# A change to a kernel

A Trainium2 kernel in raw Bass. Each change is traced through the code before it is run; then its result is given, and at the end why.

## The kernel

This version passes the check below. Parts that the changes do not touch are left out, as marked.

~~~python
import concourse.bass as bass
from concourse import mybir
from contextlib import ExitStack
F32 = mybir.dt.float32
BF16 = mybir.dt.bfloat16
F32R = mybir.dt.float32r
I32 = mybir.dt.int32
U32 = mybir.dt.uint32
ALU = mybir.AluOpType
ACT = mybir.ActivationFunctionType
AX = mybir.AxisListType
P = 128
# ... lines 13 to 15 left out
GROUP = 4
PARTS = 3
HALF = 4
# ... lines 19 to 30 left out
        self.sem = ctx.enter_context(nc.semaphore(name))
        self.per, self.unit, self.ahead = per, unit, ahead
        self.extra = 0 if first is None else first - per
    def at(self, b, k):
        extra = 0 if isinstance(b, int) and b == 0 else self.extra
        return b * (self.per * self.unit) + (k + self.ahead + extra) * self.unit
    def raised_by(self, instruction):
        return instruction.then_inc(self.sem, self.unit)
class Steps:
    def __init__(self, eng):
        self.settle = eng.drain
    def done(self, instruction):
# ... lines 43 to 64 stand in the diff
    return SAMPLES - gathered_slots(b)
def tops(b):
# ... lines 67 to 69 left out
def exists(b, ahead, graphs, in_loop):
    return in_loop or b + ahead < graphs
def build_graph_layers(nc, x, adj, w0, b0, w1, b1, a1, w2, a2, watt, w3a, b3a, w3b, b3b, out):
    B, N, C = x.shape
    T = N // P
    PAIRS = T // 2
# ... lines 76 to 78 left out
    TOP = tops(1)
# ... lines 80 to 84 left out
    with ExitStack() as ctx:
        def sb(name, shape, dt=F32):
            return ctx.enter_context(nc.sbuf_tensor(name, shape, dt))
        def ps(name, shape, dt=F32):
            return ctx.enter_context(nc.psum_tensor(name, shape, dt))
        def signal(name, per, unit=1, ahead=0, first=None):
            return Signal(ctx, nc, name, per, unit, ahead, first)
        ident = sb("ident", [P, P])
        ident_bf = sb("ident_bf", [P, P], BF16)
# ... lines 94 to 97 left out
        w0_sb = sb("w0_sb", [P, 2, P])
# ... lines 99 to 112 left out
        adj_in = sb("adj_in", [P, 2, N], I32)
        adj_bf = sb("adj_bf", [P, 2, N], BF16)
# ... lines 115 to 121 stand in the diff
        top_keys = sb("top_keys", [P, 2, TOP])
# ... lines 123 to 129 stand in the diff
        row_f = sb("row_f", [P, 2, GATHERED])
        rows = sb("rows", [P, T, GATHERED], U32)
# ... lines 132 to 136 left out
        pooled = sb("pooled", [P, T, C])
        xs = [sb(f"xs{i}", [P, T, C]) for i in range(2)]
        xt = sb("xt", [P, N])
        row_gain = sb("row_gain", [P, N])
        queries = row_gain
        work = sb("work", [P, 3, N])
# ... lines 143 to 149 stand in the diff
        bias_rest = work[0:PARTS, 2, 0:4 * P].rearrange("p (b a c) -> p b a c", b=4, a=1)
        bias_part = work[0:PARTS, 2, 4 * P:6 * P].bitcast(BF16).rearrange("p (b a c) -> p b a c", b=4, a=1)
# ... lines 152 to 156 left out
        iso_row = work[0:1, 2, :]
# ... lines 158 to 166 left out
        col_gap = sb("col_gap", [P, T])
        col_gain = sb("col_gain", [P, T])
# ... lines 169 to 183 stand in the diff
        low, high = big[:, 0:N], big[:, N:2 * N]
        low_t = low.rearrange("p (t c) -> p t c", t=T)
        high_t = high.rearrange("p (t c) -> p t c", t=T)
        heads = big[:, :].rearrange("p (t c) -> p t c", t=T)
        side_t = side[:, :].rearrange("p (t c) -> p t c", t=T)
        halves = [slice(0, 512), slice(512, 1024)]
# ... lines 190 to 202 left out
        x_loaded = [signal(f"x_loaded{i}", 1, 8) for i in range(2)]
        out_stored = signal("out_stored", 1, 16, ahead=1)
        adj_converted = signal("adj_converted", T)
# ... lines 206 to 210 left out
        rows_ready = signal("rows_ready", PAIRS)
# ... lines 212 to 215 left out
        rows_pooled = signal("rows_pooled", T)
        pooled_turned = signal("pooled_turned", 2)
        pooled_t_ready = signal("pooled_t_ready", 2)
        x_turned = signal("x_turned", 8)
        xt_ready = signal("xt_ready", 8)
# ... lines 221 to 229 stand in the diff
        row_psum = signal("row_psum", 2)
        shifts_ready = signal("shifts_ready", 2)
# ... lines 232 to 244 left out
        xw_ready = signal("xw_ready", 4)
# ... lines 246 to 251 left out
        att_heads = signal("att_heads", 4)
        att_tanh = signal("att_tanh", 4, ahead=1)
# ... lines 254 to 266 left out
        def _(sp):
            def load_adj(b, t, freed=None, count=None):
                source = adj_tiles[b, t]
                if freed is not None:
                    sp.wait_ge(freed.sem, count)
                    sp.sem_inc(loads_begun, 1)
                adj_loaded[t % 2].raised_by(sp.dma_start(adj_in[:, t % 2, :], source))
            def load_next(b, t):
                load_adj(b, t, adj_converted, adj_converted.at(b, t - 1))
            def load_x(b, slot):
                if not (isinstance(b, int) and b < 2):
                    sp.wait_ge(out_stored.sem, out_stored.at(b - 1, 0))
                sp.dma_start(xs[slot][:, :, :], x_tiles[b]).then_inc(x_loaded[slot].sem, 16)
# ... lines 280 to 290 stand in the diff
                    elif t < 2 and exists(b, 1, B, in_loop):
                        load_adj(b, t, adj_converted, adj_converted.at(b + 1, T - 1 + t))
                    else:
                        load_adj(b, t, adj_narrowed, adj_narrowed.at(b, t - 1))
# ... lines 295 to 303 stand in the diff
                load_adj(0, t)
            load_x(0, 0)
            for dst, src in loads:
                with nc.allow_non_contiguous_dma(reason="small weights"):
# ... lines 308 to 314 stand in the diff
                graph(two * 2 + 1, 1, True)
            for b in range(LOOPED, B):
                graph(b, b % 2, False)
            sp.wait_ge(out_stored.sem, out_stored.at(B, 0))
        @block.gpsimd
        def _(pool):
            nc.gpsimd.memset(ident[:, :], 0.0).then_inc(consts, 1)
# ... lines 322 to 335 left out
            steps = (count_through, 1), (count_rest, -1)
# ... lines 337 to 339 left out
            for k, (table, step) in enumerate(steps):
                nc.gpsimd.affine_select(out=table[:, :], in_=table[:, :], compare_op=ALU.is_gt, fill=0.0, base=0,
                                        pattern=[[step, P]], channel_multiplier=-step).then_inc(counting, 1)
            pool.wait_ge(counting, 4)
            for k, (table, step) in enumerate(steps):
                nc.gpsimd.affine_select(out=table[:, :], in_=table[:, :], compare_op=ALU.not_equal, fill=1.0, base=0,
                                        pattern=[[step, P]], channel_multiplier=-step).then_inc(consts, 1)
            def gather(b, t):
                if t % 2 == 0:
                    pool.wait_ge(rows_ready.sem, rows_ready.at(b, t // 2 + 1))
                if t >= RING:
                    pool.wait_ge(rows_pooled.sem, rows_pooled.at(b, t - RING + 1))
                elif not (isinstance(b, int) and b == 0):
                    before = max(range(t, T, RING))
                    pool.wait_ge(rows_pooled.sem, rows_pooled.at(b, before + 1 - T))
# ... lines 355 to 365 left out
        def _(act):
            def convert(b, slot, pair, graph, place):
                for t in (2 * pair, 2 * pair + 1):
                    act.wait_ge(adj_loaded[t % 2].sem, adj_loaded[t % 2].at(graph, place + 1))
                    adj_converted.raised_by(nc.scalar.activation(
                        adj_bf[:, t % 2, :], adj_in[:, t % 2, :], ACT.Copy,
                        accum_out=degree[slot][:, t:t + 1]))
            def narrow(b, t, place):
                act.wait_ge(adj_loaded[t % 2].sem, adj_loaded[t % 2].at(b, place + t // 2 + 1))
# ... lines 375 to 381 left out
            def take_count(b, h, j):
                act.wait_ge(count_psum.sem, count_psum.at(b, T * h + j + 1))
                if j == 0 and not (isinstance(b, int) and b == 0):
                    act.wait_ge(hot_ready.sem, hot_ready.at(b, (h - 1) * PICKED * CHUNKS))
                count_taken.raised_by(nc.scalar.copy(running[h][:, j, :], spare[:, :]))
            def feed(b, slot, layer, part, in_loop):
# ... lines 388 to 412 stand in the diff
                    act.wait_ge(xw_psum.sem, xw_psum.at(b, 2 * step + h + 1))
                    xw_ready.raised_by(nc.scalar.copy(values[:, tiles, 0:C], src[:, tiles, :]))
            def gat(b, slot, layer, in_loop):
# ... lines 416 to 428 left out
                for t in range(T):
                    if t % HALF == 0:
                        act.wait_ge(z_psum.sem, z_psum.at(b, 2 * l + t // HALF + 1))
                    last = nc.scalar.activation(values[:, t, 0:C], high_t[:, t, :], ACT.Copy,
                                                scale=values[:, t, C:C + 1])
# ... lines 434 to 438 left out
                for t in range(T):
# ... lines 440 to 442 left out
                    last = nc.scalar.activation(exp_part[:, t, :], heads[:, t, 0:C], ACT.Exp,
                                                scale=recip[:, t:t + 1])
                    if t % 4 == 3:
# ... lines 446 to 464 stand in the diff
                for t in range(T + 2):
                    if t < T:
# ... lines 467 to 474 left out
                    if t >= 2:
                        act.wait_ge(att_turned.sem, att_turned.at(b, t - 1))
                        att_t_ready.raised_by(nc.scalar.copy(probs_t[:, :, (t - 2) * P:(t - 1) * P], side_t))
# ... lines 478 to 496 stand in the diff
                    take_turned(b, b, t)
            act.wait_ge(consts, N_CONST)
            att_tanh.raised_by(nc.scalar.copy(ident_bf[:, :], ident[:, :]))
            nc.scalar.mul(ident_masked[:, :], ident[:, :], MASKED)
            nc.scalar.copy(group_key[:, :], group_key_i).then_inc(setup_done, 1)
# ... lines 502 to 509 left out
            nc.scalar.mul(neg_score_bias[:, 1:2], side[:, 256:257], 0.0).then_inc(setup_done, 1)
# ... lines 511 to 515 left out
            for j in range(T):
                take_count(0, 0, j)
# ... lines 518 to 527 stand in the diff
            for b in range(LOOPED, B):
                graph(b, b % 2, False)
        @block.tensor
        def _(pe):
            def turn_adj(b, slot, t):
                pe.wait_ge(adj_converted.sem, adj_converted.at(b, t + 1))
                if not (isinstance(b, int) and b == 0 and t == 0):
                    pe.wait_ge(adj_t_ready.sem, adj_t_ready.at(b, t))
                for j in range(T):
                    last = nc.tensor.transpose(turn[:, j, :], adj_bf[:, t % 2, j * P:(j + 1) * P], ident_bf[:, :])
                adj_turned.raised_by(last)
            def pack(b, slot, pair):
                if not (isinstance(b, int) and b == 0 and pair == 0):
                    pe.wait_ge(packed_read.sem, packed_read.at(b, pair))
                for t in (2 * pair, 2 * pair + 1):
                    pe.wait_ge(adj_t_ready.sem, adj_t_ready.at(b, t + 1))
                    for j in range(T):
                        last = nc.tensor.matmul(packed[:, t % 2, j * GP:(j + 1) * GP],
                                                adj_t[slot][:, j, t * P:(t + 1) * P], pack_w[:, :],
                                                start=True, stop=True)
                packed_ready.raised_by(last)
            def spare_counted(b, h):
                pe.wait_ge(count_taken.sem, count_taken.at(b, T * h + T))
            def spare_maxed(b, q):
                pe.wait_ge(pick_maxed.sem, pick_maxed.at(b, q + 1))
            def spare_turned(b, t):
                pe.wait_ge(adj_t_ready.sem, adj_t_ready.at(b, t + 1))
            def count(b, slot, h, j):
                if j:
                    pe.wait_ge(count_taken.sem, count_taken.at(b, T * h + j))
                    nc.tensor.matmul(spare[:, :], count_rest[:, :], adj_t[slot][:, j - 1, halves[h]], start=False,
                                     stop=False, skip_group_check=True)
                count_psum.raised_by(nc.tensor.matmul(spare[:, :], count_through[:, :], adj_t[slot][:, j, halves[h]],
                                                      start=(j == 0), stop=(j == T - 1), skip_group_check=True))
# ... lines 562 to 578 left out
            def feed(b, slot, layer, in_loop):
                ahead, pair = FEED[layer]
                if exists(b, ahead, B, in_loop):
                    feed_pair(b + ahead, (slot + ahead) % 2, pair)
            def add_bias(dst, i):
                for h in range(2):
                    nc.tensor.matmul(dst[:, HALF * h:HALF * h + HALF, :], ones_bf[:, :],
                                     bias_parts[:, i, :, :].to_broadcast([PARTS, HALF, P]),
                                     start=True, stop=False, skip_group_check=True)
            def project(dst, w, tiles, biased):
                for t in tiles:
                    last = nc.tensor.matmul(dst[:, t, :], xt[:, t * P:(t + 1) * P], w, start=not biased,
# ... lines 591 to 603 stand in the diff
                turn_x(b, slot, layer)
                for h in range(2):
                    pe.wait_ge(xt_ready.sem, xt_ready.at(b, 2 * layer + h + 1))
# ... lines 607 to 623 left out
                pe.wait_ge(col_row_read.sem, col_row_read.at(b, layer))
                if l == 0:
# ... lines 626 to 639 stand in the diff
                    if t == HALF:
                        pe.wait_ge(z_ready.sem, z_ready.at(b, layer))
                    nc.tensor.matmul(heads[:, t, 0:C + 1], iso_row[:, t * P:(t + 1) * P], value_sum[:, :],
                                     start=(t % 2 == 0), stop=False, skip_group_check=True)
                for j in range(T):
                    pe.wait_ge(gat_probs.sem, gat_probs.at(b, l * T + j + 1))
                    for t in range(T):
                        last = nc.tensor.matmul(heads[:, t, 0:C + 1], probs_t[:, j, t * P:(t + 1) * P],
                                                values[:, j, :], start=False, stop=(j == T - 1),
                                                skip_group_check=True)
                        if j == T - 1 and t % 2 == 1:
# ... lines 651 to 696 stand in the diff
                for h in range(2):
                    pe.wait_ge(xt_ready.sem, xt_ready.at(b, 6 + h + 1))
                    last = nc.tensor.matmul(high[:, halves[h]], watt_sb[:, :], xt[:, halves[h]], start=True,
# ... lines 700 to 705 left out
                pe.wait_ge(xw_ready.sem, xw_ready.at(b, 2))
# ... lines 707 to 711 left out
                for t in range(T + 2):
                    if t < T:
# ... lines 714 to 719 left out
                        for half in halves:
                            last = nc.tensor.matmul((low, high)[t % 2][:, half], ident_masked[:, :],
                                                    adj_less_1[:, t % 2, half], start=False, stop=True,
                                                    skip_group_check=True)
# ... lines 724 to 736 left out
                    if t in ATTENTION_PICKS and exists(b, 1, B, in_loop):
                        spare_maxed(b + 1, ATTENTION_PICKS[t] - 1)
                        pick(b + 1, ATTENTION_PICKS[t])
                att_heads.raised_by(first_step(0, range(4, T)))
# ... lines 741 to 772 stand in the diff
                feed_pair(0, 0, pair)
            pe.wait_ge(weights, WEIGHTS_IN)
# ... lines 775 to 798 left out
            for q in range(2 * PICKED_FIRST):
# ... lines 800 to 802 left out
                if q in FIRST_FEEDS:
                    spare_maxed(0, q)
                    feed_pair(1, 1, FIRST_FEEDS[q])
                    spare_turned(1, 2 * FIRST_FEEDS[q] + 1)
# ... lines 807 to 812 stand in the diff
            for b in range(LOOPED, B):
                graph(b, b % 2, False)
        @block.vector
        def _(dve):
            steps = Steps(dve)
            done, settle, link = steps.done, steps.settle, steps.link
# ... lines 819 to 830 left out
            def find_keys(b, slot, pair):
                two = slice(2 * pair, 2 * pair + 2)
                dve.wait_ge(packed_ready.sem, packed_ready.at(b, pair + 1))
# ... lines 834 to 844 left out
            def find_members(b, slot, pair):
# ... lines 846 to 868 left out
                if pair == PAIRS - 1:
                    dve.wait_ge(rows_ready.sem, rows_ready.at(b, PAIRS))
                    link(nc.vector.tensor_scalar(row_base[:, :], row_base[:, :], float(N), None, ALU.add))
            def pool_tile(b, slot, t):
# ... lines 873 to 875 left out
                if t == 0 and not (isinstance(b, int) and b == 0):
                    dve.wait_ge(pooled_turned.sem, pooled_turned.at(b, 0))
# ... lines 878 to 882 left out
            def side_work(b, slot, place, in_loop):
                stages = {"keys": find_keys, "members": find_members, "pool": pool_tile}
                for stage, ahead, i in SIDE[place]:
                    if exists(b, ahead, B, in_loop):
                        stages[stage](b + ahead, (slot + ahead) % 2, i)
            def split_x(b, slot):
                dve.wait_ge(x_loaded[slot].sem, x_loaded[slot].at(b, 2 - slot))
                if not (isinstance(b, int) and b == 0):
                    dve.wait_ge(hot_used.sem, hot_used.at(b, 0))
                link(nc.vector.tensor_copy(x_parts[0][:, :, :], xs[slot][:, :, :]))
                x_split.raised_by(nc.vector.tensor_tensor(x_parts[1][:, :, :], xs[slot][:, :, :],
                                                          x_parts[0][:, :, :].bitcast(F32), ALU.subtract))
            def make_hot(b, q):
                h, s = divmod(q, picked_slots(b))
                per = T // CHUNKS
                for c in range(CHUNKS):
                    dve.wait_ge(count_taken.sem, count_taken.at(b, T * h + per * (c + 1)))
                    if q or not (isinstance(b, int) and b == 0):
                        dve.wait_ge(hot_used.sem, hot_used.at(b, CHUNKS * (q - 1) + c + 1))
                    hot_ready.raised_by(nc.vector.tensor_scalar(
                        hot[c][:, :, :], running[h][:, per * c:per * (c + 1), :],
                        float(2 * (gathered_slots(b) + s) + 1), None, ALU.is_equal))
            def max_pick(b, q):
                h, s = divmod(q, picked_slots(b))
                settle()
                dve.wait_ge(hot_used.sem, hot_used.at(b, CHUNKS * (q + 1)))
                if s == 0:
                    pick_maxed.raised_by(nc.vector.tensor_copy(best_t[:, halves[h]], spare[:, :]))
# ... lines 911 to 920 stand in the diff
                settle()
                link(nc.vector.tensor_scalar(spread[:, :], moments[:, :, 1], EPS, None, ALU.add))
                link(nc.vector.tensor_scalar(guess[:, :], spread[:, :].bitcast(I32), 1, None,
# ... lines 924 to 926 left out
                for _ in range(3):
                    link(nc.vector.tensor_tensor(error[:, :], rstd[:, :], rstd[:, :], ALU.mult))
                    link(nc.vector.scalar_tensor_tensor(out=error[:, :], in0=error[:, :], scalar=-0.5,
# ... lines 930 to 950 stand in the diff
                col_row_read.raised_by(nc.vector.tensor_reduce(top_score[:, 1:2], high, AX.X, ALU.max))
                dve.wait_ge(row_psum.sem, row_psum.at(b, layer))
# ... lines 953 to 965 left out
                dve.wait_ge(row_gain_ready.sem, row_gain_ready.at(b, layer))
                for j in range(T):
# ... lines 968 to 976 stand in the diff
                    gat_recip.raised_by(nc.vector.reciprocal(recip[:, t:t + 2], heads[:, t:t + 2, C]))
                for h in range(2):
                    tiles = slice(4 * h, 4 * h + 4)
# ... lines 980 to 983 left out
                    link(nc.vector.scalar_tensor_tensor(out=xs[slot][:, tiles, :], in0=exp_part[:, tiles, :],
                                                        scalar=1.0, in1=xs[slot][:, tiles, :],
# ... lines 986 to 1010 stand in the diff
                        dve.wait_ge(logits_psum.sem, logits_psum.at(b, t + 1))
                        row_max.raised_by(nc.vector.tensor_reduce(neg_max[:, t:t + 1], (low, high)[t % 2], AX.X,
                                                                  ALU.max, negate=True))
                    if t >= 1:
# ... lines 1015 to 1018 left out
                        diag_ready.raised_by(nc.vector.tensor_scalar(
                            recip_diag[:, (t + 1) % 2, :], ident[:, :], recip[:, t - 1:t], None, ALU.mult))
# ... lines 1021 to 1045 stand in the diff
            for pair in range(2):
                find_keys(0, 0, pair)
                find_members(0, 0, pair)
# ... lines 1049 to 1072 left out
            for q in range(1, 2 * PICKED_FIRST + 1):
                if q < 2 * PICKED_FIRST:
                    make_hot(0, q)
# ... lines 1076 to 1088 stand in the diff
            for b in range(LOOPED, B):
                graph(b, b % 2, False)
# ... lines 1091 to 1107 left out
~~~

## The check

Each version is built for the chip and then run in the instruction-level simulator with its race detector on. The run must end, and the outputs must be finite and agree with the reference within bounds. A version can fail by a data race, a semaphore race, a deadlock, NaN or inf, wrong values, a read of memory that it has not written, or a refusal by the build. The simulator fills memory that was never written with NaN and refuses most reads of bytes that still belong to an earlier tile.

## Change 1, to the kernel above

~~~diff
--- before.py
+++ after.py
@@ -43,22 +43,24 @@
         pass
     def link(self, instruction):
         self.settle()
-FIRST_TILES = 12
+FIRST_TILES = 14
 FIRST_POOL = {3: 0, 7: 1, 11: 2, 15: 3, 19: 4, 23: 5}
-FIRST_LISTS = 16
-FIRST_FEEDS = {13: 0, 17: 1}
-ATTENTION_PICKS = {2: 4, 4: 5, 6: 6}
-FEED_PLACE = {0: 0, 1: 1, 2: 2, 3: 7}
+FIRST_LISTS = {13: (0, 0), 14: (1, 0), 17: (0, 1), 20: (1, 1)}
+FIRST_FEEDS = {11: 0, 15: 1, 19: 2}
+ATTENTION_PICKS = {1: 3, 2: 4, 3: 5, 4: 6, 5: 7, 6: 8}
 FEED = {0: (1, 2), 1: (1, 3), 2: (2, 0), 3: (2, 1)}
-SIDE = {"layer 0": [("keys", 1, 1)],
-        "gat 1": [("members", 1, 1)],
-        "gat 1 heads": [("keys", 1, 2), ("pool", 1, 0)],
+FEED_PLACE = {1: 0, 2: 1, 3: 6, 0: 7}
+SIDE = {"gat 1": [],
+        "gat 1 heads": [("pool", 1, 0), ("keys", 1, 2)],
         "gat 2": [("members", 1, 2)],
         "gat 2 heads": [("keys", 1, 3), ("pool", 1, 1)],
         "attention": [("members", 1, 3), ("pool", 1, 2)],
-        "steps": [("pool", 1, 3), ("keys", 2, 0), ("members", 2, 0), ("pool", 1, 4)],
-        "last step": [("pool", 1, 5)],
-        "end": [("pool", 1, 6), ("pool", 1, 7)]}
+        "tile 1": [("pool", 1, 3)],
+        "tile 4": [("pool", 1, 4)],
+        "tile 7": [("pool", 1, 5)],
+        "steps": [("keys", 2, 0), ("members", 2, 0), ("pool", 1, 6)],
+        "last step": [("pool", 1, 7)],
+        "end": [("keys", 2, 1), ("members", 2, 1)]}
 def gathered_slots(b):
     return GATHERED_FIRST if isinstance(b, int) and b == 0 else GATHERED
 def picked_slots(b):
@@ -115,7 +117,7 @@
         adj_less_1 = sb("adj_less_1", [P, 2, N], BF16)
         adj_t = [sb(f"adj_t{i}", [P, T, N], BF16) for i in range(2)]
         degree = [sb(f"degree{i}", [P, T]) for i in range(2)]
-        isolated = [sb(f"isolated{i}", [P, T]) for i in range(2)]
+        isolated = [sb(f"isolated{i}", [P, T], BF16) for i in range(2)]
         connected = [sb(f"connected{i}", [P, T]) for i in range(2)]
         pool_floor = [sb(f"pool_floor{i}", [P, T]) for i in range(2)]
         keys = sb("keys", [P, 2, G])
@@ -123,7 +125,7 @@
         top_int = sb("top_int", [P, 2, TOP], I32)
         top_base = sb("top_base", [P, 2, TOP], I32)
         top_bit = sb("top_bit", [P, GROUP, 2, TOP], I32)
-        members = sb("members", [P, 2, GROUP, TOP])
+        members = keys[:, :, 0:GROUP * TOP].rearrange("p i (g k) -> p i g k", g=GROUP)
         top_members = sb("top_members", [P, 2, TOP])
         missing = sb("missing", [P, 2, GATHERED])
         row_base = sb("row_base", [P, 1])
@@ -143,7 +145,7 @@
         relu_part = work[:, 0, :].rearrange("p (t c) -> p t c", t=T)
         exp_part = work[:, 1, :].rearrange("p (t c) -> p t c", t=T)
         probs_t = sb("probs_t", [P, T, N])
-        pooled_t = probs_t[:, 0, :]
+        pooled_t = row_gain
         bias_in = work[0:PARTS, 1, P:P + 4 * P].rearrange("p (b a c) -> p b a c", b=4, a=1)
         gat_w = [probs_t[:, 0, 0:P], gat_w1[:, :]]
         gat_wt = [gat_wt0[:, :], probs_t[:, 0, P:2 * P]]
@@ -169,15 +171,12 @@
         recip = sb("recip", [P, T])
         neg_max = sb("neg_max", [P, T])
         row_sum = sb("row_sum", [P, T])
-        stats = sb("stats", [P, T, 6])
-        moments = sb("moments", [P, T, 2])
-        rstd = sb("rstd", [P, T])
-        spread = sb("spread", [P, T])
-        guess = sb("guess", [P, T], I32)
-        error = sb("error", [P, T])
-        offset = sb("offset", [P, T])
+        sums = [tuple(sb(f"{name}{i}", [P, T] + more, dt) for name, more, dt in (
+            ("stats", [6], F32), ("moments", [2], F32), ("rstd", [], F32), ("spread", [], F32), ("guess", [], I32),
+            ("error", [], F32), ("offset", [], F32))) for i in range(2)]
         spare = ps("spare", [P, 512])
         turn = spare[:, :].bitcast(BF16).rearrange("p (j n) -> p j n", j=T)
+        iso_turn = spare[0:1, :].bitcast(BF16)
         packed = ps("packed", [P, 2, G])
         big = ps("big", [P, 4 * 512])
         side = ps("side", [P, N])
@@ -221,9 +220,12 @@
         sage_psum = signal("sage_psum", 2)
         iso_turned = signal("iso_turned", 1)
         iso_ready = signal("iso_ready", 1)
-        norm_scale = signal("norm_scale", 4)
-        x_normed = signal("x_normed", 4, ahead=1)
-        x_normed2 = signal("x_normed2", 4)
+        norm_scale = signal("norm_scale", 3)
+        x_normed = signal("x_normed", 3)
+        x_normed2 = signal("x_normed2", 3)
+        last_scale = signal("last_scale", 1)
+        last_normed = signal("last_normed", 1)
+        last_normed2 = signal("last_normed2", 1)
         cols_psum = signal("cols_psum", 2)
         col_row_psum = signal("col_row_psum", 2)
         col_row_read = signal("col_row_read", 2)
@@ -280,11 +282,9 @@
             def graph(b, slot, in_loop):
                 if exists(b, 1, B, in_loop):
                     load_x(b + 1, 1 - slot)
-                    for t in range(6, T):
-                        load_next(b + 1, t)
                 if exists(b, 2, B, in_loop):
                     for t in range(2):
-                        load_next(b + 2, t)
+                        load_adj(b + 2, t, adj_converted, adj_converted.at(b + 1, T - 1 + t))
                 for t in range(T):
                     if t < 2 and exists(b, 2, B, in_loop):
                         load_adj(b, t, adj_converted, adj_converted.at(b + 2, t + 1))
@@ -295,9 +295,9 @@
                 if exists(b, 2, B, in_loop):
                     for t in range(2, 4):
                         load_adj(b + 2, t, adj_narrowed, adj_narrowed.at(b, t + 5))
-                    for t in range(4, 6):
+                    for t in range(4, T):
                         load_next(b + 2, t)
-                sp.wait_ge(x_normed2.sem, x_normed2.at(b, 4))
+                sp.wait_ge(last_normed2.sem, last_normed2.at(b, 1))
                 out_stored.raised_by(sp.dma_start(out_tiles[b], xs[slot][:, :, :]))
             sp.sem_inc(out_stored.sem, out_stored.unit)
             for t in range(2):
@@ -308,7 +308,7 @@
                     sp.dma_start(dst, src).then_inc(weights, 16)
             for t in range(2, T):
                 load_next(0, t)
-            for t in range(6):
+            for t in range(T):
                 load_next(1, t)
             with sp.Fori(0, LOOPED // 2) as two:
                 graph(two * 2, 0, True)
@@ -388,25 +388,28 @@
                 ahead, pair = FEED[layer]
                 if exists(b, ahead, B, in_loop):
                     if part == 0:
-                        convert(b + ahead, (slot + ahead) % 2, pair, b, FEED_PLACE[layer])
+                        convert(b + ahead, (slot + ahead) % 2, pair, b - 1 if layer == 0 else b, FEED_PLACE[layer])
                     else:
                         for t in (2 * pair, 2 * pair + 1):
                             take_turned(b + ahead, (slot + ahead) % 2, t)
             def take_xt(b, layer):
-                if layer == 0 and not (isinstance(b, int) and b == 0):
-                    act.wait_ge(x_normed.sem, x_normed.at(b, 0))
+                if layer == 1 and not (isinstance(b, int) and b == 0):
+                    act.wait_ge(last_normed.sem, last_normed.at(b, 0))
+                src = side if layer == 0 else low
                 for h in range(2):
                     act.wait_ge(x_turned.sem, x_turned.at(b, 2 * layer + h + 1))
-                    xt_ready.raised_by(nc.scalar.activation(xt[:, halves[h]], low[:, halves[h]], ACT.Copy,
+                    xt_ready.raised_by(nc.scalar.activation(xt[:, halves[h]], src[:, halves[h]], ACT.Copy,
                                                             accum_out=x_sum[:, h:h + 1]))
             def norm_half(b, slot, layer):
-                act.wait_ge(norm_scale.sem, norm_scale.at(b, layer + 1))
+                rstd, offset = sums[layer == 3][2], sums[layer == 3][6]
+                scale = last_scale if layer == 3 else norm_scale
+                act.wait_ge(scale.sem, scale.at(b, 1 if layer == 3 else layer + 1))
                 for t in range(T // 2, T):
                     if layer == 3 and t == T - 1:
-                        act.wait_ge(x_normed.sem, x_normed.at(b, 4))
+                        act.wait_ge(last_normed.sem, last_normed.at(b, 1))
                     last = nc.scalar.activation(xs[slot][:, t, :], xs[slot][:, t, :], ACT.Identity,
                                                 scale=rstd[:, t:t + 1], bias=offset[:, t:t + 1])
-                x_normed2.raised_by(last)
+                (last_normed2 if layer == 3 else x_normed2).raised_by(last)
             def take_xw(b, step, src):
                 for h in range(2):
                     tiles = slice(HALF * h, HALF * h + HALF)
@@ -446,19 +449,17 @@
                         elu_ready.raised_by(last)
                 feed(b, slot, layer, 1, in_loop)
                 norm_half(b, slot, layer)
-            def graph(b, slot, in_loop):
+            def sage(b):
                 take_xt(b, 0)
                 act.wait_ge(iso_turned.sem, iso_turned.at(b, 1))
-                iso_ready.raised_by(nc.scalar.copy(iso_row[:, :], side[0:1, :]))
-                feed(b, slot, 0, 0, in_loop)
-                feed(b, slot, 0, 1, in_loop)
-                norm_half(b, slot, 0)
+                iso_ready.raised_by(nc.scalar.copy(iso_row[:, :], iso_turn))
+            def graph(b, slot, in_loop):
                 gat(b, slot, 1, in_loop)
                 gat(b, slot, 2, in_loop)
                 take_xt(b, 3)
                 act.wait_ge(q_psum.sem, q_psum.at(b, 1))
                 q_ready.raised_by(nc.scalar.mul(queries[:, :], high, float(C) ** -0.5))
-                place = 3 if exists(b, 2, B, in_loop) else 2 if exists(b, 1, B, in_loop) else -2
+                place = 2 if exists(b, 2, B, in_loop) else 1 if exists(b, 1, B, in_loop) else -3
                 for t in range(2):
                     narrow(b, t, place)
                 take_xw(b, 0, low_t)
@@ -478,19 +479,26 @@
                 for h in range(2):
                     act.wait_ge(att_heads.sem, att_heads.at(b, h + 1))
                     att_tanh.raised_by(nc.scalar.activation(xt[:, halves[h]], low[:, halves[h]], ACT.Tanh))
+                feed(b, slot, 3, 0, in_loop)
+                feed(b, slot, 3, 1, in_loop)
                 take_xw(b, 1, high_t)
-                feed(b, slot, 3, 0, in_loop)
+                if exists(b, 1, B, in_loop):
+                    sage(b + 1)
+                if exists(b, 2, B, in_loop):
+                    feed(b + 1, 1 - slot, 0, 0, in_loop)
+                    feed(b + 1, 1 - slot, 0, 1, in_loop)
                 act.wait_ge(att_tanh.sem, att_tanh.at(b, 2))
                 act.wait_ge(xw_ready.sem, xw_ready.at(b, 4))
                 for h in range(2):
                     tiles = slice(HALF * h, HALF * h + HALF)
+                    if exists(b, 2, B, in_loop):
+                        for j in range(HALF * h, HALF * h + HALF):
+                            take_count(b + 2, 0, j)
+                    if h == 1 and exists(b, 1, B, in_loop):
+                        norm_half(b + 1, 1 - slot, 0)
                     act.wait_ge(att_heads.sem, att_heads.at(b, 2 + h + 1))
                     att_tanh.raised_by(nc.scalar.activation(head[:, tiles, :], low_t[:, tiles, :], ACT.Tanh))
-                feed(b, slot, 3, 1, in_loop)
                 norm_half(b, slot, 3)
-                if exists(b, 2, B, in_loop):
-                    for j in range(T):
-                        take_count(b + 2, 0, j)
             def first_feed(b, pair):
                 convert(b, b, pair, 0, b * T // 2 + pair - FIRST_TILES // 2)
                 for t in (2 * pair, 2 * pair + 1):
@@ -518,10 +526,12 @@
             first_feed(0, 3)
             for j in range(T):
                 take_count(0, 1, j)
-            first_feed(1, 0)
-            first_feed(1, 1)
+            for pair in range(3):
+                first_feed(1, pair)
             for j in range(T):
                 take_count(1, 0, j)
+            sage(0)
+            norm_half(0, 0, 0)
             with act.Fori(0, LOOPED // 2) as two:
                 graph(two * 2, 0, True)
                 graph(two * 2 + 1, 1, True)
@@ -591,13 +601,36 @@
                                             stop=True, skip_group_check=True)
                 return last
             def turn_x(b, slot, layer):
+                dst = side if layer == 0 else low
                 for h in range(2):
                     if layer:
                         half_normed = (x_normed, x_normed2)[h]
                         pe.wait_ge(half_normed.sem, half_normed.at(b, layer))
                     for t in range(HALF * h, HALF * h + HALF):
-                        last = nc.tensor.transpose(low[:, t * P:(t + 1) * P], xs[slot][:, t, :], ident[:, :])
+                        last = nc.tensor.transpose(dst[:, t * P:(t + 1) * P], xs[slot][:, t, :], ident[:, :])
                     x_turned.raised_by(last)
+            def sage(b, slot):
+                pe.wait_ge(x_loaded[slot].sem, x_loaded[slot].at(b, 2 - slot))
+                turn_x(b, slot, 0)
+                pe.wait_ge(rows_ready.sem, rows_ready.at(b, PAIRS))
+                for t in range(T):
+                    last = nc.tensor.transpose(iso_turn[:, t * P:(t + 1) * P], isolated[slot][:, t:t + 1],
+                                               ident_bf[:, :])
+                iso_turned.raised_by(last)
+                add_bias(high_t, 0)
+                pe.wait_ge(xt_ready.sem, xt_ready.at(b, 2))
+                project(high_t, w0_sb[:, 0, :], range(T), True)
+                for h in range(2):
+                    pe.wait_ge(rows_pooled.sem, rows_pooled.at(b, 4 * h + 4))
+                    for t in range(HALF * h, HALF * h + HALF):
+                        last = nc.tensor.transpose(side[:, t * P:(t + 1) * P], pooled[:, t, :], ident[:, :])
+                    pooled_turned.raised_by(last)
+                for h in range(2):
+                    pe.wait_ge(pooled_t_ready.sem, pooled_t_ready.at(b, h + 1))
+                    for t in range(HALF * h, HALF * h + HALF):
+                        last = nc.tensor.matmul(high_t[:, t, :], pooled_t[:, t * P:(t + 1) * P], w0_sb[:, 1, :],
+                                                start=False, stop=True, skip_group_check=True)
+                    sage_psum.raised_by(last)
             def gat(b, slot, layer, in_loop):
                 l = layer - 1
                 w = gat_wt[0] if l == 0 else gat_w[1]
@@ -626,14 +659,10 @@
                     add_bias(high_t, 1)
                 z_psum.raised_by(project(high_t, w, range(HALF), l == 0))
                 z_psum.raised_by(project(high_t, w, range(HALF, T), l == 0))
-                if exists(b, 1, B, in_loop):
-                    if layer == 1:
-                        spare_turned(b + 1, 5)
-                        pick(b + 1, 0)
-                    else:
-                        spare_maxed(b + 1, 1)
-                        pick(b + 1, 2)
-                        spare_maxed(b + 1, 2)
+                if layer == 2 and exists(b, 1, B, in_loop):
+                    spare_maxed(b + 1, 0)
+                    pick(b + 1, 1)
+                    spare_maxed(b + 1, 1)
                 pe.wait_ge(row_gain_ready.sem, row_gain_ready.at(b, layer))
                 pe.wait_ge(sum_ready.sem, sum_ready.at(b, layer))
                 for t in range(T):
@@ -651,46 +680,18 @@
                             gat_heads.raised_by(last)
                     if layer == 2 and exists(b, 1, B, in_loop):
                         count(b + 1, 1 - slot, 1, j)
-                if layer == 1:
-                    if exists(b, 1, B, in_loop):
-                        spare_maxed(b + 1, 0)
-                        feed(b, slot, layer, in_loop)
-                        spare_turned(b + 1, T - 1)
-                        pick(b + 1, 1)
+                if layer == 1 and exists(b, 1, B, in_loop):
+                    spare_counted(b + 1, 0)
+                    feed(b, slot, layer, in_loop)
+                    spare_turned(b + 1, T - 1)
+                    pick(b + 1, 0)
                 elif exists(b, 1, B, in_loop):
                     spare_counted(b + 1, 1)
-                    feed(b, slot, layer, in_loop)
                     if exists(b, 2, B, in_loop):
+                        feed(b, slot, layer, in_loop)
                         spare_turned(b + 2, 1)
-                    pick(b + 1, 3)
+                    pick(b + 1, 2)
             def graph(b, slot, in_loop):
-                pe.wait_ge(x_loaded[slot].sem, x_loaded[slot].at(b, 2 - slot))
-                if not (isinstance(b, int) and b == 0):
-                    pe.wait_ge(att_tanh.sem, att_tanh.at(b, 0))
-                turn_x(b, slot, 0)
-                pe.wait_ge(rows_ready.sem, rows_ready.at(b, PAIRS))
-                for t in range(T):
-                    last = nc.tensor.transpose(side[0:1, t * P:(t + 1) * P], isolated[slot][:, t:t + 1],
-                                               ident[:, :])
-                iso_turned.raised_by(last)
-                pe.wait_ge(xt_ready.sem, xt_ready.at(b, 2))
-                add_bias(low_t, 0)
-                project(low_t, w0_sb[:, 0, :], range(T), True)
-                for h in range(2):
-                    tiles = range(4 * h, 4 * h + 4)
-                    pe.wait_ge(rows_pooled.sem, rows_pooled.at(b, 4 * h + 4))
-                    for t in tiles:
-                        last = nc.tensor.transpose(high[:, t * P:(t + 1) * P], pooled[:, t, :], ident[:, :])
-                    pooled_turned.raised_by(last)
-                    pe.wait_ge(pooled_t_ready.sem, pooled_t_ready.at(b, h + 1))
-                    for t in tiles:
-                        last = nc.tensor.matmul(low_t[:, t, :], pooled_t[:, t * P:(t + 1) * P], w0_sb[:, 1, :],
-                                                start=False, stop=True, skip_group_check=True)
-                    sage_psum.raised_by(last)
-                if exists(b, 1, B, in_loop):
-                    spare_counted(b + 1, 0)
-                    feed(b, slot, 0, in_loop)
-                pe.wait_ge(iso_ready.sem, iso_ready.at(b, 1))
                 gat(b, slot, 1, in_loop)
                 gat(b, slot, 2, in_loop)
                 turn_x(b, slot, 3)
@@ -741,32 +742,34 @@
                 pe.wait_ge(att_t_ready.sem, att_t_ready.at(b, T))
                 att_heads.raised_by(first_step(1, range(T)))
                 if exists(b, 1, B, in_loop):
-                    spare_maxed(b + 1, 6)
-                    pick(b + 1, 7)
+                    spare_maxed(b + 1, 8)
+                    pick(b + 1, 9)
+                    spare_maxed(b + 1, 9)
+                feed(b, slot, 3, in_loop)
                 add_bias(high_t, 3)
                 for h in range(2):
                     pe.wait_ge(att_tanh.sem, att_tanh.at(b, h + 1))
                     xw_psum.raised_by(project(high_t, w3_sb[1][:, :], range(HALF * h, HALF * h + HALF), True))
+                pe.wait_ge(xw_ready.sem, xw_ready.at(b, 4))
+                if exists(b, 2, B, in_loop):
+                    spare_turned(b + 2, 3)
                 if exists(b, 1, B, in_loop):
-                    spare_maxed(b + 1, 7)
-                    pick(b + 1, 8)
-                pe.wait_ge(xw_ready.sem, xw_ready.at(b, 4))
+                    sage(b + 1, 1 - slot)
+                if exists(b, 2, B, in_loop):
+                    pe.wait_ge(iso_ready.sem, iso_ready.at(b + 1, 1))
+                    for t in (4, 5):
+                        turn_adj(b + 2, slot, t)
+                    spare_turned(b + 2, 5)
                 for t in range(T):
                     for m in range(T):
                         last = nc.tensor.matmul(low_t[:, t, :], probs_t[:, m, t * P:(t + 1) * P], values[:, m, 0:C],
                                                 start=(m == 0), stop=(m == T - 1))
                     if t % HALF == HALF - 1:
                         att_heads.raised_by(last)
-                if exists(b, 1, B, in_loop):
-                    spare_maxed(b + 1, 8)
-                    feed(b, slot, 3, in_loop)
                     if exists(b, 2, B, in_loop):
-                        spare_turned(b + 2, 3)
-                    pick(b + 1, 9)
-                    if exists(b, 2, B, in_loop):
-                        spare_maxed(b + 1, 9)
-                        for j in range(T):
-                            count(b + 2, slot, 0, j)
+                        count(b + 2, slot, 0, t)
+                if exists(b, 2, B, in_loop):
+                    pack(b + 2, slot, 2)
             pe.wait_ge(consts, N_CONST)
             pe.wait_ge(setup_done, 1)
             for pair in range(3):
@@ -807,6 +810,9 @@
             spare_maxed(0, 2 * PICKED_FIRST - 1)
             for j in range(T):
                 count(1, 1, 0, j)
+            spare_counted(1, 0)
+            sage(0, 0)
+            pe.wait_ge(iso_ready.sem, iso_ready.at(0, 1))
             with pe.Fori(0, LOOPED // 2) as two:
                 graph(two * 2, 0, True)
                 graph(two * 2 + 1, 1, True)
@@ -911,10 +917,13 @@
                 else:
                     pick_maxed.raised_by(nc.vector.tensor_tensor(best_t[:, halves[h]], best_t[:, halves[h]],
                                                                  spare[:, :], ALU.max))
-            def half_stats(slot, h):
+            def half_stats(slot, h, last=False):
+                stats = sums[last][0]
                 for t in range(HALF * h, HALF * h + HALF):
                     done(nc.vector.bn_stats(stats[:, t, :], xs[slot][:, t, :]))
-            def layer_norm(slot):
+            def layer_norm(slot, last=False):
+                stats, moments, rstd, spread, guess, error, offset = sums[last]
+                scale, normed = (last_scale, last_normed) if last else (norm_scale, x_normed)
                 settle()
                 for t in range(T):
                     done(nc.vector.bn_aggr(moments[:, t, :], stats[:, t, :]))
@@ -930,21 +939,18 @@
                                                         in1=spread[:, :], op0=ALU.mult, op1=ALU.mult))
                     link(nc.vector.scalar_tensor_tensor(out=rstd[:, :], in0=error[:, :], scalar=1.5,
                                                         in1=rstd[:, :], op0=ALU.add, op1=ALU.mult))
-                norm_scale.raised_by(nc.vector.scalar_tensor_tensor(
+                scale.raised_by(nc.vector.scalar_tensor_tensor(
                     out=offset[:, :], in0=moments[:, :, 0], scalar=-1.0, in1=rstd[:, :],
                     op0=ALU.mult, op1=ALU.mult))
                 for t in range(T // 2):
-                    last = nc.vector.tensor_scalar(xs[slot][:, t, :], xs[slot][:, t, :], moments[:, t, 0:1],
-                                                   rstd[:, t:t + 1], ALU.subtract, ALU.mult)
-                x_normed.raised_by(last)
+                    end = nc.vector.tensor_scalar(xs[slot][:, t, :], xs[slot][:, t, :], moments[:, t, 0:1],
+                                                  rstd[:, t:t + 1], ALU.subtract, ALU.mult)
+                normed.raised_by(end)
             def gat(b, slot, layer, in_loop):
                 picks = exists(b, 1, B, in_loop)
-                if picks and layer == 1:
-                    split_x(b + 1, 1 - slot)
-                    make_hot(b + 1, 0)
-                elif picks:
-                    max_pick(b + 1, 1)
-                    make_hot(b + 1, 2)
+                if picks and layer == 2:
+                    max_pick(b + 1, 0)
+                    make_hot(b + 1, 1)
                 side_work(b, slot, f"gat {layer}", in_loop)
                 l = layer - 1
                 dve.wait_ge(col_row_psum.sem, col_row_psum.at(b, layer))
@@ -968,9 +974,12 @@
                     gat_probs.raised_by(nc.vector.scalar_tensor_tensor(
                         out=probs_t[:, j, :], in0=row_gain[:, :], scalar=col_gain[:, j:j + 1],
                         in1=adj_t[slot][:, j, :], op0=ALU.max, op1=ALU.mult))
-                if picks:
-                    max_pick(b + 1, 2 * layer - 2)
-                    make_hot(b + 1, 2 * layer - 1)
+                if picks and layer == 1:
+                    split_x(b + 1, 1 - slot)
+                    make_hot(b + 1, 0)
+                elif picks:
+                    max_pick(b + 1, 1)
+                    make_hot(b + 1, 2)
                 side_work(b, slot, f"gat {layer} heads", in_loop)
                 for t in range(0, T, 2):
                     dve.wait_ge(gat_heads.sem, gat_heads.at(b, (l * T + t) // 2 + 1))
@@ -986,25 +995,26 @@
                                                         op0=ALU.min, op1=ALU.add))
                     half_stats(slot, h)
                 layer_norm(slot)
-            def graph(b, slot, in_loop):
+            def sage(b, slot):
                 flat = xs[slot][:, :, :].rearrange("p t c -> p (t c)")
-                side_work(b, slot, "layer 0", in_loop)
                 for h in range(2):
                     dve.wait_ge(pooled_turned.sem, pooled_turned.at(b, h + 1))
-                    pooled_t_ready.raised_by(nc.vector.tensor_tensor(pooled_t[:, halves[h]], high[:, halves[h]],
+                    pooled_t_ready.raised_by(nc.vector.tensor_tensor(pooled_t[:, halves[h]], side[:, halves[h]],
                                                                      best_t[:, halves[h]], ALU.max))
                 for h in range(2):
                     dve.wait_ge(sage_psum.sem, sage_psum.at(b, h + 1))
-                    link(nc.vector.scalar_tensor_tensor(out=flat[:, halves[h]], in0=low[:, halves[h]], scalar=0.0,
+                    link(nc.vector.scalar_tensor_tensor(out=flat[:, halves[h]], in0=high[:, halves[h]], scalar=0.0,
                                                         in1=flat[:, halves[h]], op0=ALU.max, op1=ALU.add))
                     half_stats(slot, h)
                 layer_norm(slot)
+            def graph(b, slot, in_loop):
+                flat = xs[slot][:, :, :].rearrange("p t c -> p (t c)")
                 gat(b, slot, 1, in_loop)
                 gat(b, slot, 2, in_loop)
                 picks = exists(b, 1, B, in_loop)
                 if picks:
-                    max_pick(b + 1, 3)
-                    make_hot(b + 1, 4)
+                    max_pick(b + 1, 2)
+                    make_hot(b + 1, 3)
                 side_work(b, slot, "attention", in_loop)
                 for t in range(T + 1):
                     if t < T:
@@ -1021,25 +1031,23 @@
                     if picks and t - 1 in ATTENTION_PICKS:
                         max_pick(b + 1, ATTENTION_PICKS[t - 1])
                         make_hot(b + 1, ATTENTION_PICKS[t - 1] + 1)
+                    if f"tile {t}" in SIDE:
+                        side_work(b, slot, f"tile {t}", in_loop)
                 side_work(b, slot, "steps", in_loop)
                 if picks:
-                    max_pick(b + 1, 7)
-                    make_hot(b + 1, 8)
+                    max_pick(b + 1, 9)
                 side_work(b, slot, "last step", in_loop)
                 if picks:
-                    max_pick(b + 1, 8)
-                    make_hot(b + 1, 9)
+                    sage(b + 1, 1 - slot)
                 for h in range(2):
                     dve.wait_ge(att_tanh.sem, att_tanh.at(b, 2 + h + 1))
                     link(nc.vector.tensor_tensor(
                         flat[:, halves[h]], flat[:, halves[h]],
                         head[:, HALF * h:HALF * h + HALF, :].rearrange("p t c -> p (t c)"), ALU.add))
-                    half_stats(slot, h)
-                layer_norm(slot)
-                if picks:
-                    max_pick(b + 1, 9)
+                    half_stats(slot, h, True)
+                layer_norm(slot, True)
                 side_work(b, slot, "end", in_loop)
-            x_normed.raised_by(nc.vector.memset(row_base[:, :], 0.0))
+            nc.vector.memset(row_base[:, :], 0.0)
             dve.wait_ge(consts, N_CONST)
             settle()
             dve.wait_ge(setup_done, 1)
@@ -1076,13 +1084,13 @@
                 max_pick(0, q - 1)
                 if q in FIRST_POOL:
                     pool_tile(0, 0, FIRST_POOL[q])
-                if q == FIRST_LISTS:
-                    find_keys(1, 1, 0)
-                elif q == FIRST_LISTS + 1:
-                    find_members(1, 1, 0)
+                if q in FIRST_LISTS:
+                    stage, pair = FIRST_LISTS[q]
+                    (find_keys, find_members)[stage](1, 1, pair)
             for t in range(len(FIRST_POOL), T):
                 pool_tile(0, 0, t)
             dve.wait_ge(setup_done, 3)
+            sage(0, 0)
             with dve.Fori(0, LOOPED // 2) as two:
                 graph(two * 2, 0, True)
                 graph(two * 2 + 1, 1, True)
~~~

### Trace

1. Hunks in diff order.
- Schedule tables: the attention picks go from three to six, "tile n" places appear, keys/members of pair 1 move to "end" two graphs ahead.
- `isolated` becomes BF16; `members` becomes a view of `keys`; `pooled_t` becomes `row_gain`.
- Norm scratch is doubled as `sums`; `iso_turn` is a BF16 view of partition 0 of `spare`.
- Signals: `norm_scale`/`x_normed`/`x_normed2` become per 3 without ahead; `last_scale`, `last_normed`, `last_normed2` are new.
- Sync engine: the `load_next` loads for graph 1 are all in the prologue, and the store waits `last_normed2`.
- Scalar: `sage(b + 1)`, feed 0 and `norm_half(b + 1...)` move inside graph b, and `take_count(b + 2...)` moves up within it, the last two around the final tanh of `low_t`.
- Tensor: `sage` uses `side`, `high` and `spare`; the head of `graph` is removed, with its waits on `x_loaded`, `att_tanh.at(b, 0)`, `iso_ready`; `pack(b + 2, slot, 2)` moves to the end.
- Vector: `sage(b + 1)` runs before the final tanh add; picks and lists are rescheduled.

2. Is the pick chain still complete? For graph b+1, vector issues `make_hot` 0 in gat 1, then max 0/hot 1 and max 1/hot 2 in gat 2, max 2/hot 3 before attention, max 3..8 with hot 4..9 at tiles 1..6, and max 9 after "steps". Tensor picks 0 (end of gat 1), 1 and 2 (gat 2), 3..8 (attention), 9. Each later pick is preceded by `spare_maxed` of the previous. Matched.

3. Do the split counts agree? `x_normed` rises once in sage(b) and once in each gat: 3b+1, 3b+2, 3b+3. `turn_x` at layers 1, 2, 3 waits for exactly those. `last_normed` rises once per graph. The removed initial raise goes with the removed `ahead=1`. Sound.

4. Is `pooled_t = row_gain` free? `queries` shares the bytes, and logits matmuls of graph b read it. The vector write waits `pooled_turned`, raised by transposes issued after those matmuls; matmuls complete in program order. The next writer of `row_gain` follows `sage_psum`, the norm and the layer 1 turn. Closed.

5. `side` in `sage(b+1)`: the x transposes follow `pe.wait_ge(att_t_ready.sem, att_t_ready.at(b, T))`, so the probability copies are finished. The pooled transposes follow `xt_ready.at(b, 2)` (with b the sage graph). `high` is rewritten by `add_bias(high_t, 0)` after `xw_ready.at(b, 4)`. `xt` is rewritten by scalar only after `take_xw(b, 1, high_t)` saw both `xw_psum` counts. All ordered.

6. `iso_turn`: [1,1024] bf16 is 2 KiB, which is one bank of `spare`. The input, identity and output are all BF16, and each transpose writes 128 elements starting on a word boundary, so every element lands properly. Its predecessors in `spare` are pick 9 (waited by `spare_maxed(b + 1, 9)`) and the turn of tile 3 (`spare_turned(b + 2, 3)`). Its reader is closed by `iso_ready` before `turn_adj(b+2, ...)` when b+2 exists. The other users of `work[0:1, 2, :]` are partly left out; nothing is claimed there.

7. `members` on `keys`: the order of stages for one slot-less buffer is keys 2, members 2, keys 3, members 3, keys 0, members 0, keys 1, members 1. They alternate, so no keys are lost between stages; the internals of `find_members` are left out.

8. Feeding and packing: pair 2 of b+2 is turned by `turn_adj` 4 and 5 and packed at the end; pair 3 goes by FEED layer 1. `pack(b + 2, slot, 2)` waits `packed_read.at(b + 2, 2)`, which needs keys of pair 1, found in "end". Pair 1 was fed at layer 3, before, so vector can reach it. No cycle.

9. Now the removed wait `pe.wait_ge(att_tanh.sem, att_tanh.at(b, 0))`. With ahead=1 it meant that all four tanh reads of the preceding graph were over, among them the two of `low_t`. Who replaces it? The first tensor work of graph(b) is now `gat(b, slot, 1)`, whose first instruction is `turn_x(b, slot, 1)`, writing `dst = low`. It waits `x_normed.at(b, 1)` for half 0 and `x_normed2.at(b, 1)` for half 1.

10. When are those raised, relative to the tanh reads? Vector runs `sage(b + 1, 1 - slot)` before `dve.wait_ge(att_tanh.sem, att_tanh.at(b, 2 + h + 1))`, so `x_normed` of the next graph does not imply either read. Scalar at h == 1 runs `norm_half(b + 1, 1 - slot, 0)`, then waits `att_heads.at(b, 4)`, then reads `low_t[:, 4:8]`. So `x_normed2` precedes the read of half 1.

11. Is there another path? In a middle trip, yes: tensor ends graph b with `pack(b + 2, slot, 2)`, waiting on `find_keys(b + 2, 1)`, which vector runs in "end", after both `att_tanh` waits. That orders `low` for every b with a graph b+2.

12. The last transition, b = B-2: `exists(b, 1)` holds and `exists(b, 2)` does not. Since in-loop graphs assume b+2, this graph is unrolled. Tensor runs `sage(B-1)`, the eight `low_t` groups with no counts and no pack, and goes straight to graph(B-1): `turn_x(B-1, slot, 1)`. Half 0 waits only `x_normed` = 3(B-1)+1, raised by vector before its tanh wait. Half 1 waits `x_normed2`, raised by scalar before its tanh of half 1. The printed lines run from `def gat` through `w = ...` to `turn_x` without a gap, so no unseen wait lies between.

13. Consequence: transposes into `low[:, 512:1024]` and the scalar tanh of the same bank have no order; likewise half 0. Scalar's own `last_normed.at(b, 0)` wait in `take_xt` holds scalar, not tensor. In time, `att_heads` 4 releases the tanh of 512 columns while tensor needs only four transposes before writing that bank. The Trainium skill's PSUM page says a tensor write and a scalar read in one bank and quadrant at once is a collision, and hardware does not arbitrate.

14. The remaining places: separate `sums` keep the two norms apart; `best_t` is read by sage after max 9 on vector itself; `take_count(b + 2, 0, j)` interleaves with tensor counts j = 0..7 in the same order, so no stall; `pool_tile` 7 precedes sage on vector, so `rows_pooled` reaches 8. The reordered adjacency loads rest partly on left-out lines.

15. Weighing: values and progress look right in the steady state, where the pack wait accidentally stands in for the removed one. At B-2 to B-1 nothing stands in, on any schedule. The forecast is an unordered write of `low` against the final tanh reads, reported by the race detector.

Verdict before the run: it fails with a data race (chance of passing: 17 in 100).

### Result

The version failed with a data race.

~~~text
PsumBankConflict: PSUM bank conflict (core 0): PE WRITE(big) and the earlier Activation READ(big) both use PSUM bank 2, partitions 0-31, and nothing orders them: the earlier instruction is Activation instruction #1063 and engine PE is only synchronized with Activation instructions through #1061.
Prior Instruction I-2517 : ACT Activation wait:S[att_heads]>=27 out=[dt.float32@xt_set:[[1024, 128], [1, 512]]] in=[dt.float32@big_set:[[2048, 128], [1, 512]], 0, 1, 0] func=ActivationFunctionType.Tanh  update:S[att_tanh]++1
Current Instruction I-6637 :  PE Matmult wait:S[x_normed]>=22 out=[dt.float32@big_set:[[2048, 128], [1, 128]]] in=[dt.float32@ident_set:[[128, 128], [1, 128]], dt.float32@xs1_set:[[1024, 128], [1, 128]]] start_tensor_calc=True stop_tensor_calc=True is_transpose=True tile_size=(128, 128) tile_position=(0, 0) 
~~~

## Trying a fix

Step 12 found it: `att_heads` 27 = 4·6+3 is graph 6's final tanh of half 0, and `x_normed` 22 = 3·7+1 is `turn_x(7, 1, 1)`. The deleted `att_tanh.at(b, 0)` wait must return before `gat(b, slot, 1)`; it covers both halves.

~~~diff
--- before.py
+++ after.py
@@ -693,4 +693,5 @@
                     pick(b + 1, 2)
             def graph(b, slot, in_loop):
+                pe.wait_ge(att_tanh.sem, att_tanh.at(b, 0))
                 gat(b, slot, 1, in_loop)
                 gat(b, slot, 2, in_loop)
~~~

`att_tanh.at(b, 0)` is 4b+1: the initial raise plus four per earlier graph, so graph 0 passes at once and graph 7 waits for 29. The last two tanh reads need only `att_heads`, counts and sage sums issued earlier by tensor, so no cycle arises. Later raises need this graph's `att_heads`, hence follow the wait. The remaining risk is a hidden fault in the last graph; its narrow place of -3 fits the load counts, assuming the likely `adj_loaded` declaration. Chance of passing: 85 in 100.

The patched version passed the check.

The pass confirms that the restored wait orders the transposes into `low` after the final tanh reads; the patched version was not run on a chip. It cures the fault. Half 0 now also waits for the tanh of half 1, an overlap given up. "need only `att_heads`, counts and sage sums" is too narrow: `norm_half` waits for vector's `norm_scale`, and `take_count` can wait for `hot_ready`. The `adj_loaded` arithmetic rested on a left-out declaration.

## Why change 1 failed

The deciding rule, from the message and the Trainium skill's PSUM page, is that a TensorE write and a ScalarE read of one bank and quadrant need an order between them. Before the change, the `att_tanh` wait at the head of `graph` gave it. On a chip, hardware does not arbitrate: an overlap raises an error and can corrupt the read.

The trace in hindsight. The forecast was right. Steps 9, 10 and 12 decided it, and the message bears out the half 0 race of step 12. Step 13 also named half 1; the patched version waits for that read too. Its "needs only four transposes" leaves out the `x_normed2` wait that step 12 names; that wait does not order the half 1 read, so the conclusion stands. Step 7 left the inside of `find_members` open, steps 6 and 14 left other `work` users and part of the adjacency loads open, and step 11 relies on `packed_read` being raised in `find_keys`, whose lines are left out. The patched version adds only the wait and passes, which settles the doubts of steps 6, 7 and 14 for this check, not for a chip. It does not test step 11, because the new wait orders every transition; that the report names graphs 6 and 7 only agrees with it. That graph 7 is the last is an inference, since the value of `B` is not printed.

To carry over. When a change moves a stage into the previous iteration and drops the wait at an iteration's head, find what now orders the next use of each buffer or PSUM bank that wait guarded, and test the transition where the look-ahead work is absent, because that work may be the only remaining order.
